# A change to a kernel

A Trainium2 kernel in raw Bass. Each change is traced through the code before it is run; then its result is given, and at the end why.

## The inputs

From the reference program:

~~~python
kernel_name = 'mk_recurrent_d1_jaxref_r8_f075e5'
~~~

The reference program's inputs, by name, type and shape:

~~~text
L0_attn_x: float32 [2, 1024, 128]
L0_attn_W_in: float32 [384, 128]
L0_attn_conv_w: float32 [192, 4]
L0_attn_conv_b: float32 [192]
L0_attn_W_gates: float32 [384, 192]
L0_attn_b_gates: float32 [384]
L0_attn_forget_base: float32 [192]
L0_attn_W_out: float32 [128, 192]
L0_ffn_Wqkv: float32 [6, 128, 3072]
L0_ffn_q_scale: float32 [6, 64]
L0_ffn_k_scale: float32 [6, 64]
L0_ffn_Wo: float32 [6, 1024, 128]
L0_ffn_ln_g: float32 [6, 128]
L0_ffn_ln_b: float32 [6, 128]
L0_ffn_W1: float32 [6, 128, 682]
L0_ffn_b1: float32 [6, 682]
L0_ffn_W2: float32 [6, 341, 128]
L0_ffn_b2: float32 [6, 128]
~~~

## The kernel

This version passes the check below. Parts that the changes do not touch are left out, as marked.

~~~python
import math
from contextlib import ExitStack
from dataclasses import dataclass
import numpy as np
import concourse.bass as bass
from concourse import mybir
F32 = mybir.dt.float32
I32 = mybir.dt.int32
F32R = mybir.dt.float32r
BF16 = mybir.dt.bfloat16
ALU = mybir.AluOpType
ACT = mybir.ActivationFunctionType
AX = mybir.AxisListType
P = 128
B, SEQ, DIM = 2, 1024, 128
# ... lines 16 to 18 left out
DEPTH, HEADS, DH, WINDOW = 6, 16, 64, 32
INNER = HEADS * DH
HP = HEADS // 2
# ... lines 22 to 25 left out
LN_EPS = 1e-5
# ... lines 27 to 30 left out
COLS = 512
# ... lines 32 to 34 left out
class Step:
# ... lines 36 to 50 left out
    def first(self):
# ... lines 52 to 58 left out
    def __add__(self, k):
        return Step(self.l, self.t + k)
    def __sub__(self, k):
        return Step(self.l, self.t - k)
def valid(step):
    return not step.fixed or 0 <= step.n < STEPS
def qn_order(i):
    order = []
# ... lines 67 to 75 stand in the diff
    order = []
    for b in range(B):
        if valid(i - 2):
            order += [("probs", b, f) for f in range(2)]
        if valid(i - 1):
            order += [("qk", b, f) for f in (2, 3, 0, 1)]
    return order
def pv_order(i):
    order = []
    for b in range(B):
        if valid(i - 2):
            order += [("pv", b, f) for f in range(2)]
        if valid(i - 2) or valid(i - 3) or (b == 0 and valid(i - 5)):
            order += [("out", b)]
    return order
def fill(order, i, what):
    if i.fixed:
        n = sum(len(order(Step(0, k))) for k in range(i.n)) + order(i).index(what)
        return n % 2, n // 2 + 1
    full = order(i)
    n = sum(len(order(Step(0, k))) for k in range(LOOP)) + full.index(what)
    return n % 2, i.l * (TILES * len(full) // 2) + (i.t - LOOP) * (len(full) // 2) + n // 2 + 1
def exists(order, i, what):
    return not i.fixed or (i.n >= 0 and what in order(i))
def build(nc, a):
    with ExitStack() as ctx:
        def sb(name, shape, dt=F32):
            return ctx.enter_context(nc.sbuf_tensor(name, shape, dt))
        def sem(name):
            return ctx.enter_context(nc.semaphore(name))
# ... lines 106 to 108 left out
        ident = sb("ident", [P, P])
# ... lines 110 to 112 left out
        recurrent_branch(nc, a, x, xmid, branch, ident, eps_col, s_const, w)
        layers(nc, a, x, xmid, ident, w)
        combine(nc, a, x, branch, ident)
def recurrent_branch(nc, a, x, xmid, branch, ident, eps_col, s_const, w):
    with ExitStack() as ctx:
        def sb(name, shape, dt=F32):
            return ctx.enter_context(nc.sbuf_tensor(name, shape, dt))
        def sem(name):
            return ctx.enter_context(nc.semaphore(name))
# ... lines 122 to 167 left out
        with nc.Block() as block:
            @block.sync
            def _(sp):
# ... lines 171 to 173 left out
                sp.dma_start(ident[:, :], a["ident"]).then_inc(s_const, 16)
# ... lines 175 to 198 left out
            def _(dve):
# ... lines 200 to 209 left out
                v.tensor_tensor(nw[:, :], rstd[:, :], rstd[:, :], ALU.mult).then_inc(s_nw, 1)
                dve.wait_ge(s_nw, 1)
                v.tensor_tensor(nw[:, :], nw[:, :], ve[:, :], ALU.mult).then_inc(s_nw, 1)
                dve.wait_ge(s_nw, 2)
                v.tensor_scalar(nw[:, :], nw[:, :], -0.5, 1.5, ALU.mult, ALU.add).then_inc(s_nw, 1)
                dve.wait_ge(s_nw, 3)
                v.tensor_tensor(rstd[:, :], rstd[:, :], nw[:, :], ALU.mult).then_inc(s_nw, 1)
                dve.wait_ge(s_nw, 4)
                for t in range(NT):
                    v.tensor_scalar(xt(t), xt(t), mv[:, t, 0:1], rstd[:, t:t + 1],
                                    ALU.subtract, ALU.mult).then_inc(s_xn, 1)
                dve.wait_ge(s_const, 16)
                v.tensor_scalar(w.centre_w[:, :], ident[:, :], -1.0 / DIM, None, ALU.add).then_inc(w.centre_ready, 1)
# ... lines 223 to 230 left out
                link(v.tensor_scalar(tmp[0][:, :, :], fb, -1.0, None, ALU.mult))
# ... lines 232 to 236 left out
                link(v.tensor_tensor(tmp[3][:, :, :], tmp[3][:, :, :], e[:, :, :], ALU.mult))
                link(v.tensor_tensor(tmp[4][:, :, :], tmp[3][:, :, :], tmp[3][:, :, :], ALU.mult))
                link(v.tensor_scalar(tmp[5][:, :, :], tmp[4][:, :, :], 1.0 / 17, 1.0 / 15, ALU.mult, ALU.add))
                for k in (13, 11, 9, 7, 5, 3, 1):
                    link(v.tensor_tensor(tmp[5][:, :, :], tmp[5][:, :, :], tmp[4][:, :, :], ALU.mult))
                    link(v.tensor_scalar(tmp[5][:, :, :], tmp[5][:, :, :], 1.0 / k, None, ALU.add))
                link(v.tensor_tensor(tmp[5][:, :, :], tmp[5][:, :, :], tmp[3][:, :, :], ALU.mult))
                link(v.tensor_scalar(tmp[6][:, :, :], fb, 0.0, None, ALU.max))
                link(v.tensor_scalar(tmp[5][:, :, :], tmp[5][:, :, :], 2.0, None, ALU.mult))
                link(v.tensor_tensor(tmp[6][:, :, :], tmp[6][:, :, :], tmp[5][:, :, :], ALU.add))
                link(v.tensor_scalar(c8[:, :, :], tmp[6][:, :, :], -8.0, None, ALU.mult))
                for q, g in enumerate(GROUPS):
                    dve.wait_ge(s_xh, q + 1)
                    pg = g // 2
                    for k in range(CONV_K):
                        src = xh[:, g, k:k + SEQ]
                        if k == 0:
                            v.tensor_scalar(y[:, g, :], src, par[:, pg, 0:1], par[:, pg, 4:5],
                                            ALU.mult, ALU.add).then_inc(s_conv, 1)
                        else:
                            dve.wait_ge(s_conv, CONV_K * q + k)
                            v.scalar_tensor_tensor(y[:, g, :], src, par[:, pg, k:k + 1], y[:, g, :],
                                                   ALU.mult, ALU.add).then_inc(s_conv, 1)
                dve.wait_ge(s_conv, 3 * CONV_K)
                for q, g in enumerate(GROUPS):
                    dve.wait_ge(s_al, q + 1)
                    v.tensor_tensor(drive[:, g, :], alpha[:, g, :], alpha[:, g, :], ALU.mult).then_inc(s_a2, 1)
                    dve.wait_ge(s_a2, 2 * q + 1)
                    v.tensor_scalar(drive[:, g, :], drive[:, g, :], -1.0, 1.0, ALU.mult, ALU.add).then_inc(s_a2, 1)
                for q, g in enumerate(GROUPS):
                    dve.wait_ge(s_be, q + 1)
                    v.tensor_tensor(drive[:, g, :], drive[:, g, :], y[:, g, :], ALU.mult).then_inc(s_dr, 1)
                for q, g in enumerate(GROUPS):
                    dve.wait_ge(s_i, q + 1)
                    dve.wait_ge(s_dr, 3 if q == 0 else 3 + q)
                    v.tensor_tensor(drive[:, g, :], drive[:, g, :], sig_in[:, g, :], ALU.mult).then_inc(s_dr, 1)
                    dve.wait_ge(s_dr, 4 + q)
                    v.tensor_tensor_scan(sig_in[:, g, :], alpha[:, g, :], drive[:, g, :], 0.0,
                                         ALU.mult, ALU.add).then_inc(s_h, 1)
                    dve.wait_ge(s_h, 2 * q + 1)
                    dve.wait_ge(s_g, q + 1)
                    v.tensor_tensor(gate[:, g, :], gate[:, g, :], sig_in[:, g, :], ALU.mult).then_inc(s_h, 1)
# ... lines 279 to 319 left out
            def _(pe):
                mm = nc.tensor.matmul
                pe.wait_ge(s_const, 16)
                for t in range(NT):
                    pe.wait_ge(s_xn, t + 1)
                    m = nc.tensor.transpose(ps[:, t // 4, (t % 4) * P:(t % 4 + 1) * P], xt(t), ident[:, :])
# ... lines 326 to 328 left out
                def from_x(c0, b):
                    for half in range(2):
                        pe.wait_ge(s_xT, 2 * b + half + 1)
                        rhs = x[:, b, 1 + half * COLS:1 + (half + 1) * COLS]
                        mm(ps[:, bank(b, half), :], w_in[:, c0:c0 + HID_LO], rhs, start=True, stop=True)
                        m = mm(ps[HID_HI * b:HID_HI * (b + 1), bank(2, half), :], w_in[:, c0 + HID_LO:c0 + HIDDEN], rhs,
                               start=True, stop=True)
                    m.then_inc(s_pe, 1)
                def from_y(c0, b):
                    hi = slice(HID_HI * b, HID_HI * (b + 1))
                    for half in range(2):
                        cols = slice(half * COLS, (half + 1) * COLS)
                        for out, m0, m1 in ((ps[:, bank(b, half), :], c0, c0 + HID_LO),
                                            (ps[hi, bank(2, half), :], c0 + HID_LO, c0 + HIDDEN)):
                            mm(out, wg_lo[:, m0:m1], y[:, b, cols], start=True, stop=False)
                            m = mm(out, wg_hi[hi, m0:m1], y[hi, 2, cols], start=False, stop=True)
# ... lines 345 to 368 left out
def layer_tiles(nc, ctx, a, xmid):
    def sb(name, shape, dt=F32):
        return ctx.enter_context(nc.sbuf_tensor(name, shape, dt))
    def sem(name):
        return ctx.enter_context(nc.semaphore(name))
# ... lines 374 to 384 left out
    w.rot = sb("rot", [P, TILES, 4 * DH])
    w.scales = sb("scales", [P, 4 * DH])
# ... lines 387 to 389 left out
    w.v_own = per_stream("v_own", [P, INNER])
    w.v_back = per_stream("v_back", [P, INNER])
    w.qbd = sb("qbd", [P, HP, 4, 2, WINDOW])
    w.kT = per_stream("kT", [P, HP, WINDOW + P])
    w.pbd = sb("pbd", [P, HP, 2, 2, 2, WINDOW])
    w.consts, w.cleared, w.centre_ready = sem("consts_loaded"), sem("cleared"), sem("centre_w_ready")
    w.wqkv_in, w.hi_ready, w.lo_ready = [[sem(f"w{n}_{what}") for n in "qkv"] for what in ("loaded", "high", "low")]
# ... lines 397 to 409 left out
    def load_scales(sp, l):
        row = a["scales"][bass.ds(l * 4 * DH, 4 * DH)]
# ... lines 412 to 434 left out
    def clear(g):
        for b in range(B):
            g.memset(w.kT[b][:, :, :], 0.0)
            g.memset(w.v_own[b][:, :], 0.0)
            g.memset(w.v_back[b][:, :], 0.0)
        g.memset(w.qbd[:, :, :, :, :], 0.0)
        g.memset(w.pbd[:, :, :, :, :, :], 0.0)
# ... lines 442 to 448 left out
def layers(nc, a, x, xmid, ident, w):
    with ExitStack() as ctx:
        def sb(name, shape, dt=F32):
            return ctx.enter_context(nc.sbuf_tensor(name, shape, dt))
        def sem(name):
            return ctx.enter_context(nc.semaphore(name))
        def per_stream(name, shape):
            return [sb(f"{name}{b}", shape) for b in range(B)]
        w_hi, w_lo, wo, w1, w2, ln_gb, b2, b1, rot, scales, centre_w, mean_col, ones, v_own, v_back, qbd, kT, pbd = (
            w.w_hi, w.w_lo, w.wo, w.w1, w.w2, w.ln_gb, w.b2, w.b1, w.rot, w.scales, w.centre_w, w.mean_col, w.ones,
            w.v_own, w.v_back, w.qbd, w.kT, w.pbd)
        tab = sb("tab", [P, 4, DH])
# ... lines 461 to 467 left out
        ss, rinv = (per_stream(n, [P, 2 * HEADS + B]) for n in ("ss", "rinv"))
        newt, floored, lnv = (sb(n, [P, 2 * HEADS + B]) for n in ("newt", "floored", "log_ss"))
# ... lines 470 to 475 left out
        fc, fsq, fxn, diag = (sb(n, [P, B, P]) for n in ("fc", "fsq", "fxn", "diag"))
        hid = sb("hid", [P, len(FF_CHUNKS), B, P])
        ps_qn = [ctx.enter_context(nc.psum_tensor(f"ps_qn{i}", [P, COLS], F32)) for i in range(2)]
        ps_tr = [ctx.enter_context(nc.psum_tensor(f"ps_tr{i}", [P, COLS], F32)) for i in range(2)]
        ps_s = ctx.enter_context(nc.psum_tensor("ps_s", [P, HP, 2, 2 * WINDOW], F32))
        ps_pv = [ctx.enter_context(nc.psum_tensor(f"ps_pv{i}", [P, COLS], F32)) for i in range(2)]
        DOWN = slice(P, P + B * P)
        VAR = P + B * P
        consts, cleared, centre_ready, lo_ready, wo_in, gb_in, w1_in, w2_in, b2_in = (
            w.consts, w.cleared, w.centre_ready, w.lo_ready, w.wo_in, w.gb_in, w.w1_in, w.w2_in, w.b2_in)
        qn_full, qn_done = [[sem(f"qn_{n}{i}") for i in range(2)] for n in ("filled", "evacuated")]
        tr_full, tr_done = [[sem(f"tr_{n}{i}") for i in range(2)] for n in ("filled", "evacuated")]
        pv_full, pv_done = [[sem(f"pv_{n}{i}") for i in range(2)] for n in ("filled", "evacuated")]
# ... lines 489 to 492 left out
        squared, ss_sum, newton, logged, rooted, added, qk_ready = map(streams, (
            "squared", "ss_sum", "newton", "logged", "rooted", "added", "qk_ready"))
        v_carried, v_moved, k_carried = map(streams, ("v_carried", "v_moved", "k_carried"))
# ... lines 496 to 498 left out
        diag_ready, fxn_ready, gel_ready = map(sem, ("diag_ready", "fxn_ready", "gelu_ready"))
        NEWTON = 5
        def cols(step, lead):
            return slice(step.tile * P + lead, step.tile * P + lead + P)
        def after_first(eng, semaphore, value, step):
            if not step.first:
                eng.wait_ge(semaphore, value)
        def wait_fill(eng, sems, order, i, what):
            if exists(order, i, what):
                bank, n = fill(order, i, what)
                eng.wait_ge(sems[bank], n)
        def ring_free(eng, done, bank, count):
            if not (isinstance(count, int) and count == 1):
                eng.wait_ge(done[bank], count - 1)
# ... lines 513 to 516 left out
        def root_span(s, b, n):
            return 0 if valid(s) else 2 * HEADS, 2 * HEADS + B if b == 0 and valid(n) else 2 * HEADS
# ... lines 519 to 528 left out
        with nc.Block() as block:
            @block.sync
            def _(sp):
# ... lines 532 to 537 left out
                def shift_xmid(i):
# ... lines 539 to 541 left out
                    for b in range(B):
                        wait_fill(sp, pv_done, pv_order, i - 1, ("out", b))
                    if not n.first:
                        wait_fill(sp, qn_full, qn_order, i - 1, "centre")
                    sp.dma_start(fx[0:64, :, :], xmid[0:64, :, cols(n, 1)]).then_inc(fx_in, 16)
                    sp.dma_start(fx[64:P, :, :], xmid[64:P, :, cols(n, 0)]).then_inc(fx_in, 16)
                def carry_k(i, b):
                    j = i - 1
                    if not valid(j) or j.first:
# ... lines 551 to 554 left out
                def move_v(i, b):
# ... lines 556 to 558 left out
                    if j.first:
                        sp.wait_ge(cleared, 1)
                    else:
                        wait_fill(sp, pv_full, pv_order, i, ("pv", b, 1))
                    sp.dma_start(v_back[b][0:WINDOW, :], v_own[b][P - WINDOW:P, :]).then_inc(v_carried[b], 16)
                    wait_fill(sp, qn_done, qn_order, j, ("qkv", b, 5))
                    sp.dma_start(v_back[b][WINDOW:P, :], v_new[b][0:P - WINDOW, :]).then_inc(v_moved[b], 16)
                    sp.wait_ge(v_carried[b], (j.n + 1) * 16)
                    sp.dma_start(v_own[b][:, :], v_new[b][:, :]).then_inc(v_moved[b], 16)
                def load_weights(i, b):
# ... lines 569 to 578 left out
                    if (i.t, b) == (1, 1):
                        wait_fill(sp, pv_full, pv_order, i, ("out", 1))
# ... lines 581 to 584 left out
                    elif (i.t, b) == (3, 1):
                        wait_fill(sp, qn_full, qn_order, i, ("up", 2))
# ... lines 587 to 589 left out
                    elif (i.t, b) == (4, 0):
                        wait_fill(sp, pv_full, pv_order, i, ("out", 0))
                        w.load_w2(sp, l)
                        wait_fill(sp, pv_done, pv_order, i, ("out", 0))
# ... lines 594 to 601 left out
                sp.dma_start(fc[:, :, :], a["mask"]).then_inc(mask_in, 16)
# ... lines 603 to 606 left out
            def _(pe):
                mm, tr = nc.tensor.matmul, nc.tensor.transpose
                def flat(t):
                    return t[:, :, :].rearrange("p b t -> p (b t)")
                def next_bank(i, what):
                    bank, n = fill(qn_order, i, what)
                    ring_free(pe, qn_done, bank, n)
                    return bank
                def qkv(i, b, chunks):
# ... lines 616 to 620 left out
                    for c in chunks:
                        bank = next_bank(i, ("qkv", b, c))
                        part = slice(c * COLS, (c + 1) * COLS)
                        mm(ps_qn[bank][:, :], xs_hi[b][:, :], w_hi[:, part], start=True, stop=False)
                        mm(ps_qn[bank][:, :], xs_hi[b][:, :], w_lo[:, part], start=False, stop=False)
                        mm(ps_qn[bank][:, :], xs_lo[b][:, :], w_hi[:, part], start=False, stop=True).then_inc(qn_full[bank], 1)
                def transpose_probs(i, b):
# ... lines 628 to 631 left out
                    for f in range(2):
                        bank, n = fill(tr_order, i, ("probs", b, f))
                        ring_free(pe, tr_done, bank, n)
                        for m in range(4):
                            last = tr(ps_tr[bank][:, m * P:(m + 1) * P],
                                      pr[b][:, 4 * f + m, :, :].rearrange("p u k -> p (u k)"), ident[:, :])
                        last.then_inc(tr_full[bank], 1)
                def transpose_qk(i, b, k):
                    j = i - 1
                    if not valid(j):
                        return
                    pe.wait_ge(qk_ready[b], 2 * j.n + (1 if k else 2))
                    for f in (2 * k, 2 * k + 1):
                        bank, n = fill(tr_order, i, ("qk", b, f))
                        ring_free(pe, tr_done, bank, n)
                        for m in range(4):
                            last = tr(ps_tr[bank][:, m * P:(m + 1) * P], qkr[b][:, (4 * f + m) * P:(4 * f + m + 1) * P],
                                      ident[:, :])
                        last.then_inc(tr_full[bank], 1)
                def scores(i, b):
                    j = i - 1
                    if not valid(j):
                        return
                    if b or not j.first:
                        pe.wait_ge(s_read, 2 * j.n + b)
                    for f in range(2):
                        rows = slice(64 * f, 64 * f + 64)
                        mm(ps_s[:, 4 * f:4 * f + 4, :, :].rearrange("p m u k -> p m (u k)"), sel_bf[rows, :],
                           mask_bf[rows, min(j.tile, 1):min(j.tile, 1) + 1, :].broadcast_to([64, 4, P]), start=True, stop=False)
                    for f in (2, 3):
                        wait_fill(pe, tr_done, tr_order, i, ("qk", b, f))
                    for hp in range(HP):
                        if hp % 4 == 0:
                            wait_fill(pe, tr_done, tr_order, i, ("qk", b, hp // 4))
                        for u in range(2):
                            for odd in range(2):
                                w = 2 * u + odd
                                last = mm(ps_s[64 * odd:64 * odd + 64, hp, u, :],
                                          qbd[:, hp, w, :, :].rearrange("p h q -> p (h q)"),
                                          kT[b][:, hp, WINDOW * w:WINDOW * (w + 2)], start=False,
                                          stop=(hp % 4 == 3 and u == 1))
                    last.then_inc(s_full, 1)
                def probs_v(i, b):
                    j = i - 2
                    if not valid(j):
                        return
                    pe.wait_ge(v_moved[b], (j.n + 1) * 32)
                    pe.wait_ge(v_carried[b], (j.n + 1) * 16)
                    for f in range(2):
                        wait_fill(pe, tr_done, tr_order, i, ("probs", b, f))
                        bank, n = fill(pv_order, i, ("pv", b, f))
                        ring_free(pe, pv_done, bank, n)
                        for m in range(8):
                            hp, odd = 4 * f + m // 2, m % 2
                            v = (v_own if odd else v_back)[b]
                            for h in range(2):
                                head = 2 * hp + h
                                last = mm(ps_pv[bank][DH * h:DH * (h + 1), m * DH:(m + 1) * DH], v[:, head * DH:(head + 1) * DH],
                                          pbd[:, hp, odd, h, :, :].rearrange("p u q -> p (u q)"), start=True, stop=True)
                        last.then_inc(pv_full[bank], 1)
                def ffn_down(i):
                    m = i - 5
                    if not valid(m):
                        return
                    bank, k = fill(pv_order, i, ("out", 0))
                    ring_free(pe, pv_done, bank, k)
                    pe.wait_ge(w2_in, (m.layer + 1) * 32)
                    wait_fill(pe, qn_done, qn_order, i - 1, ("up", 2))
                    for c, (r, w) in enumerate(FF_CHUNKS):
                        last = mm(ps_pv[bank][:, DOWN], w2[0:w, c, :], hid[0:w, c, :, :].rearrange("p b t -> p (b t)"),
                                  start=(c == 0), stop=(c == len(FF_CHUNKS) - 1))
                    if not valid(i - 3):
                        last.then_inc(pv_full[bank], 1)
                def out_projection(i, b):
# ... lines 706 to 708 left out
                    bank, k = fill(pv_order, i, ("out", b))
                    ring_free(pe, pv_done, bank, k)
                    if valid(j):
                        pe.wait_ge(wo_in, (j.layer + 1) * 16)
                        for f in range(2):
                            wait_fill(pe, pv_done, pv_order, i, ("pv", b, f))
                        for hp in range(HP):
                            last = mm(ps_pv[bank][:, 0:P], wo[:, hp, :], oT[:, hp, :, :].rearrange("p a c -> p (a c)"),
                                      start=(hp == 0), stop=(hp == HP - 1))
                    if b == 0 and valid(n):
                        wait_fill(pe, qn_done, qn_order, i, "centre")
                        for s in range(B):
                            last = mm(ps_pv[bank][:, VAR + s:VAR + s + 1], fsq[:, s, :], mean_col[:, :], start=True, stop=True)
                    if b == 0 or not valid(n):
                        last.then_inc(pv_full[bank], 1)
                def ffn_broadcast(i):
# ... lines 725 to 727 left out
                    bank, k = fill(pv_order, i, ("out", 1))
                    pe.wait_ge(diag_ready, n.n + 1)
                    mm(ps_pv[bank][:, DOWN], ones[:, :], flat(diag), start=True, stop=True).then_inc(pv_full[bank], 1)
                def ffn_centre(i):
                    n = i - 3
                    if not valid(n):
                        return
                    pe.wait_ge(fx_in, (n.n + 1) * 32)
                    bank = next_bank(i, "centre")
                    mm(ps_qn[bank][:, 0:B * P], centre_w[:, :], flat(fx), start=True, stop=True).then_inc(qn_full[bank], 1)
                def ffn_up(i, c):
# ... lines 739 to 742 left out
                        pe.wait_ge(w1_in, (m.layer + 1) * 32)
                        pe.wait_ge(fxn_ready, m.n + 1)
                    r, w = FF_CHUNKS[c]
                    bank = next_bank(i, ("up", c))
                    mm(ps_qn[bank][0:w, 0:B * P], w1[:, r:r + w], flat(fxn), start=True, stop=True)
                    mm(ps_qn[bank][0:w, B * P:2 * B * P], w1[:, FF + r:FF + r + w], flat(fxn),
                       start=True, stop=True).then_inc(qn_full[bank], 1)
                def half(i, b):
# ... lines 751 to 762 stand in the diff
                        qkv(i, b, (4,))
                        transpose_qk(i, b, 0)
                    else:
                        ffn_up(i, 0)
                        ffn_up(i, 1)
                        transpose_qk(i, b, 0)
                        qkv(i, b, (4,))
                        ffn_broadcast(i)
                        ffn_up(i, 2)
                    qkv(i, b, (5,))
                    scores(i, b)
# ... lines 774 to 778 left out
            def _(act):
# ... lines 780 to 782 left out
                def round_x(t, b):
# ... lines 784 to 786 left out
                    if not t.first:
                        wait_fill(act, qn_full, qn_order, t - 1, ("qkv", b, 5))
                    f(xs_hi[b][:, :], xsh[b][:, :], ACT.Copy).then_inc(xs_high[b], 1)
                def evac_probs(i, b, k):
                    j = i - 2
                    if not valid(j):
                        return
                    pi, pb = before(i, b)
                    if k == 0:
                        wait_fill(act, pv_full, pv_order, pi, ("pv", pb, 1))
                    bank, n = fill(tr_order, i, ("probs", b, k))
                    act.wait_ge(tr_full[bank], n)
                    for u in range(2):
                        rows = slice(DH * u, DH * (u + 1))
                        last = f(pbd[rows, 4 * k:4 * k + 4, :, :, u, :].rearrange("p m a h q -> p (m a h) q"),
                                 ps_tr[bank][rows, :].rearrange("p (x q) -> p x q", q=WINDOW), ACT.Copy)
                    last.then_inc(tr_done[bank], 1)
                def square(i, b, c):
                    if not valid(i):
                        return
                    bank, n = fill(qn_order, i, ("qkv", b, c))
                    act.wait_ge(qn_full[bank], n)
# ... lines 809 to 812 left out
                    f(sq[:, c * COLS:(c + 1) * COLS], ps_qn[bank][:, :], ACT.Square).then_inc(squared[b], 1)
                def evac_pv(i, b):
# ... lines 815 to 818 left out
                    wait_fill(act, pv_full, pv_order, pi, ("out", pb))
                    for k in range(2):
                        bank, n = fill(pv_order, i, ("pv", b, k))
                        act.wait_ge(pv_full[bank], n)
                        f(oT[:, 4 * k:4 * k + 4, :, :].rearrange("p m a c -> p (m a c)"), ps_pv[bank][:, :],
                          ACT.Copy).then_inc(pv_done[bank], 1)
                def evac_k(i, b):
# ... lines 826 to 829 left out
                    for k in range(2):
                        bank, n = fill(tr_order, i, ("qk", b, 2 + k))
                        act.wait_ge(tr_full[bank], n)
                        f(kT[b][:, 4 * k:4 * k + 4, WINDOW:],
                          ps_tr[bank][:, :].rearrange("p (m t) -> p m t", m=4), ACT.Copy).then_inc(tr_done[bank], 1)
                def evac_q(i, b):
# ... lines 836 to 838 left out
                    if b or not j.first:
                        act.wait_ge(s_full, 2 * j.n + b)
                    for k in range(2):
                        bank, n = fill(tr_order, i, ("qk", b, k))
                        act.wait_ge(tr_full[bank], n)
                        for h in range(2):
                            rows = slice(DH * h, DH * (h + 1))
                            last = f(qbd[rows, 4 * k:4 * k + 4, :, h, :],
                                     ps_tr[bank][rows, :].rearrange("p (m w q) -> p m w q", m=4, w=4), ACT.Copy)
                        last.then_inc(tr_done[bank], 1)
# ... lines 849 to 853 left out
                def inverse_root(s, b, n):
# ... lines 855 to 857 left out
                    act.wait_ge(newton[b], NEWTON * s.n + 1)
                    f(lnv[:, lo:hi], floored[:, lo:hi], ACT.Ln).then_inc(logged[b], 1)
                    act.wait_ge(logged[b], s.n + 1)
                    if hi > 2 * HEADS:
                        after_first(act, diag_ready, n.n, n)
                    f(rinv[b][:, lo:hi], lnv[:, lo:hi], ACT.Exp, scale=-0.5).then_inc(rooted[b], 1)
                def ffn_square(i):
                    n = i - 3
                    if not valid(n):
                        return
                    bank, k = fill(qn_order, i, "centre")
                    act.wait_ge(qn_full[bank], k)
                    if not n.first:
                        wait_fill(act, pv_done, pv_order, i - 1, ("out", 1))
                    f(fc[:, :, :].rearrange("p b t -> p (b t)"), ps_qn[bank][:, 0:B * P], ACT.Copy)
# ... lines 873 to 888 stand in the diff
                        return
                    bank, k = fill(qn_order, i, ("up", c))
                    act.wait_ge(qn_full[bank], k)
                    if c == 0 and not m.first:
                        wait_fill(act, pv_full, pv_order, i, ("out", 0))
                    w = FF_CHUNKS[c][1]
                    f(hid[0:w, c, :, :].rearrange("p b t -> p (b t)"), ps_qn[bank][0:w, B * P:2 * B * P], ACT.Gelu,
                      bias=b1[0:w, len(FF_CHUNKS) + c:len(FF_CHUNKS) + c + 1], scale=1.0).then_inc(gel_ready, 1)
                def round_weights(out, weights):
                    return f(out, weights, ACT.Copy)
                def split_high(l, part):
                    wait_fill(act, qn_full, qn_order, Step(l - 1, TILES - 1), ("qkv", 1, 2 * part + 1))
                    w.split_high(round_weights, act, l, part)
                def half(i, b):
# ... lines 903 to 926 stand in the diff
                    evac_q(i, b)
                    if b == 1:
                        ffn_gelu(i, 2)
                    if b == 1 and valid(i - 4):
                        nc.scalar.preload_act_table_set("natural_log_exp_and_others")
                    if new_layer:
                        split_high(i.layer + 1, 1)
# ... lines 934 to 938 left out
            def _(dve):
                v = nc.vector
                def rotate(i, b, c):
                    if not valid(i):
                        return
                    k, part = c // 2, slice(c * COLS, (c + 1) * COLS)
                    bank, n = fill(qn_order, i, ("qkv", b, c))
                    if c % 2 == 0:
                        if b:
                            dve.wait_ge(added[0], 2 * i.n + k + 1)
                        elif not i.first:
                            dve.wait_ge(added[1], 2 * i.n + k - 1)
# ... lines 951 to 961 stand in the diff
                                    ALU.mult).then_inc(qn_done[bank], 1)
                def square_sums(i, b):
                    if not valid(i):
                        return
                    dve.wait_ge(squared[b], 4 * i.n + 4)
                    after_first(dve, newton[b], NEWTON * i.n, i)
                    v.tensor_reduce(ss[b][:, 0:2 * HEADS], sq[:, :].rearrange("p (h d) -> p h d", d=DH),
                                    AX.X, ALU.add).then_inc(ss_sum[b], 1)
                def evac_v(i, b, c):
                    if not valid(i):
                        return
                    bank, n = fill(qn_order, i, ("qkv", b, c))
                    dve.wait_ge(qn_full[bank], n)
                    if c == 4:
                        after_first(dve, v_moved[b], i.n * 32, i)
# ... lines 977 to 983 left out
                def less_max(j, b):
# ... lines 985 to 987 left out
                    wait_fill(dve, tr_full, tr_order, j + 1, ("probs", b, 1))
                    v.tensor_tensor(pr[b][:, :, :, :].rearrange("p m u k -> p (m u) k"),
                                    ps_s[:, :, :, :].rearrange("p m u k -> p (m u) k"),
                                    rmax[b][:, :].unsqueeze(2).broadcast_to([P, 2 * HP, 2 * WINDOW]),
# ... lines 992 to 1004 left out
                def residual(bank, j, b):
                    return v.tensor_tensor(xmid[:, b, cols(j, 1)].rearrange("p (u a q) -> p a u q", u=2, a=2),
                                           ps_pv[bank][:, 0:P].rearrange("p (a u q) -> p a u q", u=2, a=2),
                                           x[:, b, cols(j, 1)].rearrange("p (u a q) -> p a u q", u=2, a=2), ALU.add)
                def take_out0(i):
                    if not exists(pv_order, i, ("out", 0)):
                        return
                    j, n, m = i - 2, i - 3, i - 5
                    bank, k = fill(pv_order, i, ("out", 0))
                    dve.wait_ge(pv_full[bank], k)
                    if valid(n):
                        if not n.first:
                            dve.wait_ge(newton[0], NEWTON * i.n)
                        last = v.tensor_scalar(ss[0][:, 2 * HEADS:], ps_pv[bank][:, VAR:VAR + B], LN_EPS, None, ALU.add)
                    if valid(j):
                        last = residual(bank, j, 0)
                    if valid(m):
                        dve.wait_ge(b2_in, (m.layer + 1) * 16)
                        last = v.scalar_tensor_tensor(x[:, :, cols(m, 1)],
                                                      ps_pv[bank][:, DOWN].rearrange("p (b t) -> p b t", b=B),
                                                      b2[:, 0:1], xmid[:, :, cols(m, 1)], ALU.add, ALU.add)
                    last.then_inc(pv_done[bank], 1)
                def take_out1(i):
                    if not exists(pv_order, i, ("out", 1)):
                        return
                    j, m = i - 2, i - 3
                    bank, k = fill(pv_order, i, ("out", 1))
                    dve.wait_ge(pv_full[bank], k)
                    if valid(j):
                        last = residual(bank, j, 1)
                    if valid(m):
                        wait_fill(dve, qn_full, qn_order, i, ("up", 2))
                        dve.wait_ge(gb_in, (m.layer + 1) * 16)
                        last = v.scalar_tensor_tensor(fxn[:, :, :].rearrange("p b t -> p (b t)"), ps_pv[bank][:, DOWN],
                                                      ln_gb[:, SM_G:SM_G + 1], fc[:, :, :].rearrange("p b t -> p (b t)"),
                                                      ALU.mult, ALU.mult)
                    last.then_inc(pv_done[bank], 1)
                def ffn_gate(i, c):
# ... lines 1043 to 1046 left out
                    bank, k = fill(qn_order, i, ("up", c))
                    dve.wait_ge(gel_ready, 3 * m.n + c + 1)
                    gel = hid[0:w, c, :, :].rearrange("p b t -> p (b t)")
                    v.scalar_tensor_tensor(gel, ps_qn[bank][0:w, 0:B * P], b1[0:w, c:c + 1], gel,
                                           ALU.add, ALU.mult).then_inc(qn_done[bank], 1)
# ... lines 1052 to 1074 left out
                wait_fill(dve, pv_done, pv_order, Step(DEPTH - 1, TILES + DRAIN - 1), ("out", 0))
            @block.gpsimd
            def _(pool):
                g = nc.gpsimd
                def tables(i):
                    if not valid(i):
                        return
                    if not i.first:
                        for c in (2, 3):
                            wait_fill(pool, qn_done, qn_order, i - 1, ("qkv", 1, c))
                    pool.wait_ge(w.scales_in, (i.layer + 1) * 16)
                    g.tensor_tensor(tab[:, :, :].rearrange("p k d -> p (k d)").unsqueeze(1),
                                    rot[:, i.tile:i.tile + 1, :], scales[:, :].unsqueeze(1),
                                    ALU.mult).then_inc(tab_ready, 1)
                def pause():
                    g.tensor_tensor(idle[:, :], neg_half[:, :], neg_half[:, :], ALU.add)
                def floor(s, b, n):
# ... lines 1092 to 1096 left out
                    if hi > 2 * HEADS:
                        wait_fill(pool, pv_done, pv_order, s, ("out", 0))
                    pause()
                    g.tensor_scalar(floored[:, lo:hi], ss[b][:, lo:hi], NORM_FLOOR_SQ, None, ALU.max).then_inc(newton[b], 1)
                def newton_step(s, b, n):
# ... lines 1102 to 1104 left out
                    y, t, wf = rinv[b][:, lo:hi], newt[:, lo:hi], floored[:, lo:hi]
                    pool.wait_ge(rooted[b], s.n + 1)
                    g.tensor_tensor(t, y, y, ALU.mult).then_inc(newton[b], 1)
                    pool.wait_ge(newton[b], NEWTON * s.n + 2)
                    g.tensor_tensor(t, t, wf, ALU.mult).then_inc(newton[b], 1)
                    pool.wait_ge(newton[b], NEWTON * s.n + 3)
                    pause()
                    g.tensor_scalar(t, t, -0.5, 1.5, ALU.mult, ALU.add).then_inc(newton[b], 1)
                    pool.wait_ge(newton[b], NEWTON * s.n + 4)
                    g.tensor_tensor(y, y, t, ALU.mult).then_inc(newton[b], 1)
                def add(i, b, k):
                    if not valid(i):
                        return
                    for c in (2 * k, 2 * k + 1):
                        wait_fill(pool, qn_done, qn_order, i, ("qkv", b, c))
                    part = slice(k * INNER, (k + 1) * INNER)
                    g.tensor_tensor(qk[b][:, part], qk[b][:, part], t2[:, part], ALU.add).then_inc(added[b], 1)
                def scale(s, b, k):
                    if not valid(s):
                        return
                    if k == 1:
                        pool.wait_ge(newton[b], NEWTON * (s.n + 1))
                    pool.wait_ge(added[b], 2 * s.n + k + 1)
                    if not s.first:
                        for c in (2 * k, 2 * k + 1):
                            wait_fill(pool, tr_full, tr_order, s, ("qk", b, c))
                    part = slice(k * INNER, (k + 1) * INNER)
                    g.tensor_tensor(qkr[b][:, part].rearrange("p (h d) -> p h d", d=DH),
                                    qk[b][:, part].rearrange("p (h d) -> p h d", d=DH),
                                    rinv[b][:, k * HEADS:(k + 1) * HEADS].unsqueeze(2)
                                    .broadcast_to([P, HEADS, DH]), ALU.mult).then_inc(qk_ready[b], 1)
                def scale_probs(j, b):
# ... lines 1137 to 1139 left out
                    rows = pr[b][:, :, :, :].rearrange("p m u k -> p (m u) k")
                    g.tensor_tensor(rows, rows, rrec[b][:, :].unsqueeze(2).broadcast_to([P, 2 * HP, 2 * WINDOW]),
                                    ALU.mult).then_inc(probs_ready[b], 1)
                def shift_fxn(i):
                    m = i - 4
                    if not valid(m):
                        return
                    wait_fill(pool, pv_done, pv_order, i - 1, ("out", 1))
# ... lines 1148 to 1153 stand in the diff
                    pool.wait_ge(xs_high[b], t.n + 1)
                    g.tensor_tensor(xs_lo[b][:, :], xsh[b][:, :], xs_hi[b][:, :].bitcast(F32),
                                    ALU.subtract).then_inc(xs_ready[b], 1)
                def half(i, b):
                    s, other = norm_tile(i, b)
                    new_layer = i.t == TILES - 1 and b == 1 and not i.last_layer
                    newton_step(s, other, i - 3)
                    scale(s, other, 1)
                    scale(s, other, 0)
                    if i.t == 0 and b == 0 and i.past_first_layer:
                        w.split_low(g, pool, i.layer, 2)
# ... lines 1165 to 1170 stand in the diff
                    if new_layer:
                        w.split_low(g, pool, i.layer + 1, 0)
                    if b == 1:
                        tables(i + 1)
                    floor(i, b, i - 3)
                    if new_layer:
                        w.split_low(g, pool, i.layer + 1, 1)
# ... lines 1178 to 1185 left out
def combine(nc, a, x, branch, ident):
    with ExitStack() as ctx:
        def sem(name):
            return ctx.enter_context(nc.semaphore(name))
# ... lines 1190 to 1199 left out
        with nc.Block() as block:
# ... lines 1201 to 1215 left out
            def _(dve):
# ... lines 1217 to 1222 left out
                for q in range(QUARTERS):
                    dve.wait_ge(sig_ready, q + 1)
                    v.tensor_tensor(quarter(sig, q), quarter(sig, q), quarter(x, q, 1), ALU.mult).then_inc(silu_ready, 1)
                    dve.wait_ge(silu_ready, q + 1)
                    v.tensor_tensor(quarter(sig, q), quarter(sig, q), quarter(branch, q), ALU.mult).then_inc(prod_ready, 1)
# ... lines 1228 to 1231 left out
            def _(pe):
                for t in range(NT):
# ... lines 1234 to 1236 left out
                    m = nc.tensor.transpose(ps[:, t // 4, (t % 4) * P:(t % 4 + 1) * P], sig[:, b, k * P:(k + 1) * P], ident[:, :])
                    if t % 4 == 3:
                        m.then_inc(tr_full, 1)
def rotary_constants():
    f = np.float32
    half = np.arange(0, DH, 2, dtype=f)
    inv_freq = (f(1.0) / np.power(f(10000.0), half / f(DH))).astype(f)
    t = np.arange(SEQ, dtype=f)
    freqs = (t[:, None] * inv_freq[None, :]).astype(f)
    base = ((half + f(0.4 * DH)) / f(1.4 * DH)).astype(f)
# ... lines 1247 to 1254 left out
    return np.ascontiguousarray(tab.reshape(TILES, P, 4 * DH).transpose(1, 0, 2))
def mask_constants():
# ... lines 1257 to 1260 left out
    for odd in range(2):
        for t in range(2):
            for u in range(2):
                valid = ok & ((k >= WINDOW) if t == 0 and u == 0 and odd == 0 else True)
                m[:, odd, :, t, u, :] = np.where(valid, 0.0, MASKED)
    spread = np.zeros((2, 2, WINDOW, 2, 2, WINDOW), np.float32)
    for odd in range(2):
        for row in range(WINDOW):
            spread[:, odd, row, odd, :, row] = 1.0
    return m.reshape(P, 2, P), spread.reshape(P, P)
def kernel(L0_attn_x, L0_attn_W_in, L0_attn_conv_w, L0_attn_conv_b, L0_attn_W_gates, L0_attn_b_gates,
# ... lines 1272 to 1281 left out
    swap = np.r_[DH // 2:DH, 0:DH // 2]
# ... lines 1283 to 1289 left out
    mask, sel = mask_constants()
    arrays = {
# ... lines 1292 to 1294 left out
        "rot": rotary_constants(), "mask": mask, "sel": sel, "no_keys": np.zeros((P, HP, WINDOW), np.float32), "ident": np.eye(P, dtype=np.float32),
# ... lines 1296 to 1302 left out
~~~

## The check

Each version is built for the chip and then run in the instruction-level simulator with its race detector on. The run must end, and the outputs must be finite and agree with the reference within bounds. A version can fail by a data race, a semaphore race, a deadlock, NaN or inf, wrong values, a read of memory that it has not written, or a refusal by the build. The simulator fills memory that was never written with NaN and refuses most reads of bytes that still belong to an earlier tile. The race detector takes semaphore waits and drains, with what follows from them, as order. Queue order serves between TensorE's matmuls and transposes, except in the row-tile case below; on another engine it does not order a compute instruction's write after an earlier compute instruction's read, whatever the distance. It also counts as data races, when nothing orders them, two engines on one PSUM bank and 32-partition quadrant, reads included; two matmuls from different row tiles of one tiling mode into one bank and quadrant; and two Pool instructions in which different Q7 cores both read or both write the same 16 partitions, the cores being counted from each operand's start partition. A wait on an engine's compute instruction covers its earlier compute instructions. Most reads of SBUF or PSUM bytes last written under another tensor's name are refused, padding included.

## Change 1, to the kernel above

~~~diff
--- before.py
+++ after.py
@@ -67,9 +67,8 @@
     for b in range(B):
         new = valid(i)
         up = b == 1 and valid(i - 4)
-        order += [("qkv", b, 0), ("qkv", b, 1)] * new
+        order += [("qkv", b, c) for c in range(4)] * new
         order += ["centre"] * (b == 0 and valid(i - 3))
-        order += [("qkv", b, 2), ("qkv", b, 3)] * new
         order += [("up", 0), ("up", 1)] * up + [("qkv", b, 4)] * new + [("up", 2)] * up + [("qkv", b, 5)] * new
     return order
 def tr_order(i):
@@ -751,12 +750,12 @@
                     transpose_probs(i, b)
                     qkv(i, b, (0, 1))
                     probs_v(i, b)
-                    if b == 0:
-                        ffn_centre(i)
                     qkv(i, b, (2,))
                     if b == 0:
                         ffn_down(i)
                     qkv(i, b, (3,))
+                    if b == 0:
+                        ffn_centre(i)
                     out_projection(i, b)
                     transpose_qk(i, b, 1)
                     if b == 0:
@@ -873,16 +872,6 @@
                     if not n.first:
                         wait_fill(act, pv_full, pv_order, i - 1, ("out", 0))
                     f(fsq[:, :, :].rearrange("p b t -> p (b t)"), ps_qn[bank][:, 0:B * P], ACT.Square).then_inc(qn_done[bank], 1)
-                def ffn_diag(i):
-                    n = i - 3
-                    if not valid(n):
-                        return
-                    act.wait_ge(newton[0], NEWTON * (i.n + 1))
-                    if not n.first:
-                        wait_fill(act, pv_full, pv_order, i - 1, ("out", 1))
-                    for s in range(B):
-                        last = nc.scalar.mul(diag[:, s, :], ident[:, :], rinv[0][:, 2 * HEADS + s:2 * HEADS + s + 1])
-                    last.then_inc(diag_ready, 1)
                 def ffn_gelu(i, c):
                     m = i - 4
                     if not valid(m):
@@ -903,24 +892,23 @@
                     new_layer = i.t == TILES - 1 and b == 1 and not i.last_layer
                     inverse_root(*norm_tile(i, b), i - 3)
                     evac_probs(i, b, 0)
+                    evac_probs(i, b, 1)
                     square(i, b, 0)
-                    evac_probs(i, b, 1)
                     square(i, b, 1)
                     evac_pv(i, b)
-                    if b == 0:
-                        ffn_square(i)
                     if i.t == 0 and b == 0 and i.past_first_layer:
                         split_high(i.layer, 2)
                     square(i, b, 2)
                     exps(*softmax_tile(i, b))
                     square(i, b, 3)
+                    if b == 0:
+                        ffn_square(i)
                     if b == 1 and valid(i - 4):
                         nc.scalar.preload_act_table(ACT.Gelu)
                     evac_k(i, b)
                     if b == 1:
                         ffn_gelu(i, 0)
                         ffn_gelu(i, 1)
-                        ffn_diag(i)
                     round_x(*next_tile(i, b))
                     if new_layer:
                         split_high(i.layer + 1, 0)
@@ -951,11 +939,12 @@
                     if c == 0:
                         dve.wait_ge(tab_ready, i.n + 1)
                         after_first(dve, qk_ready[b], 2 * i.n, i)
-                    dve.wait_ge(squared[b], 4 * i.n + c + 1)
+                    dve.wait_ge(qn_full[bank], n)
                     swapped = ps_qn[bank][:, :].rearrange("p (h s d) -> p h s d", s=2, d=DH // 2)[:, :, ::-1, :]
                     v.tensor_tensor(t2[:, part].rearrange("p (h s d) -> p h s d", s=2, d=DH // 2), swapped,
                                     tab[:, 2 * k + 1:2 * k + 2, :].rearrange("p o (s d) -> p o s d", s=2)
                                     .broadcast_to([P, HEADS // 2, 2, DH // 2]), ALU.mult)
+                    dve.wait_ge(squared[b], 4 * i.n + c + 1)
                     v.tensor_tensor(qk[b][:, part].rearrange("p (h d) -> p h d", d=DH),
                                     ps_qn[bank][:, :].rearrange("p (h d) -> p h d", d=DH),
                                     tab[:, 2 * k:2 * k + 1, :].broadcast_to([P, HEADS // 2, DH]),
@@ -1148,6 +1137,16 @@
                     pool.wait_ge(gb_in, (m.layer + 1) * 16)
                     g.tensor_tensor(fxn[:, :, :], fxn[:, :, :], ln_gb[:, SM_B:SM_B + 1].unsqueeze(2).broadcast_to([P, B, P]),
                                     ALU.add).then_inc(fxn_ready, 1)
+                def spread_roots(i):
+                    n = i - 3
+                    if not valid(n):
+                        return
+                    pool.wait_ge(newton[0], NEWTON * (i.n + 1))
+                    if not n.first:
+                        wait_fill(pool, pv_full, pv_order, i - 1, ("out", 1))
+                    g.tensor_tensor(diag[:, :, :], ident[:, :].unsqueeze(1).broadcast_to([P, B, P]),
+                                    rinv[0][:, 2 * HEADS:].unsqueeze(2).broadcast_to([P, B, P]),
+                                    ALU.mult).then_inc(diag_ready, 1)
                 def low_x(t, b):
                     if not valid(t):
                         return
@@ -1165,6 +1164,8 @@
                     add(i, b, 0)
                     if b == 0:
                         shift_fxn(i)
+                    else:
+                        spread_roots(i)
                     add(i, b, 1)
                     scale_probs(*softmax_tile(i, b))
                     low_x(*next_tile(i, b))
~~~

### Trace

1. The diff, hunk by hunk.
- `qn_order`: "centre" moves behind `("qkv", b, 3)`. This alters the `ps_qn` banks and the `qn_full`/`qn_done` counts.
- PE `half`: `ffn_centre` moves behind `qkv(i, b, (3,))`.
- ACT: `ffn_diag` is removed. It read `ident` and `rinv[0]`, wrote `diag`, and incremented `diag_ready`.
- ACT `half`: `evac_probs(i, b, 1)` moves before `square(i, b, 0)`, `ffn_square` moves behind `square(i, b, 3)`, and the `ffn_diag` call goes.
- DVE `rotate`: a wait on `qn_full[bank]` replaces the `squared[b]` wait before the first `tensor_tensor`. The `squared[b]` wait now stands between the two `tensor_tensor` instructions. Touched: `ps_qn`, `t2`, `qk`.
- Pool: `spread_roots` is added, writing `diag` and incrementing `diag_ready`.
- Pool `half`: `spread_roots(i)` is called at b == 1, between `add(i, b, 0)` and `add(i, b, 1)`.

2. `qn_order` by hand. At i = 0 only the six "qkv" entries per b exist, 12 in all, so qkv(0,0,0..5) take banks 0,1,0,1,0,1 with counts 1,1,2,2,3,3. The two orders agree here. With every stage live, b = 0 has 7 entries and b = 1 has 9, 16 in all, so the parity carries over each step. For b = 0 the new banks, relative to the start, are qkv0..3 on 0,1,0,1, centre on 0, qkv4 on 1, qkv5 on 0. The b = 1 half starts on 1. PE issues qkv 0,1,2,3, then centre, then 4 and 5, so the issue order matches the list. Producer and consumers compute their counts from the one `fill`, so the numbers agree.

3. Does the moved centre make a cycle? It now reuses the bank of qkv2, so `next_bank` waits for `qn_done` from `rotate(i, 0, 2)`. `out_projection(i, 0)` follows it on PE, and DVE's `take_out0` waits for that projection. A DVE order with `take_out0` ahead of `rotate(i, 0, 2)` would lock. Before the change, centre reused qkv0's bank, and qkv2 and qkv3 reused the banks of qkv1 and centre, so the projection did not need that rotate. DVE's `half` lies in lines left out, so this cannot be settled from the print. It can arise only once `valid(i - 3)` holds, so from i = 3.

4. ACT's order around centre. `ffn_square` now follows `square(i, b, 3)`, whose `qn_full` PE raises before centre. `evac_pv` comes before both and feeds `out_projection`. `wait_fill(pe, qn_done, qn_order, i, "centre")` needs `ffn_square`, which needs centre filled, and PE has issued centre before that wait. This closes among the printed lines, except for what `exps` may need from DVE.

5. `evac_probs(i, b, 1)` before `square(i, b, 0)`. It waits for `tr_full` of `("probs", b, 1)`. PE issues `transpose_probs` ahead of `qkv(i, b, (0, 1))`, so the fill does not depend on the square. The `pbd` reuse is still guarded by the k == 0 wait on `pv_full`, taken earlier on the same queue.

6. `spread_roots`. Who writes `rinv[0][:, 2 * HEADS:]` before it is read? ACT's `Exp` does, and then `newton_step(s, other, i - 3)`, which at b == 1 handles stream 0. Its last multiply raises `newton[0]` to NEWTON * (i.n + 1), exactly the value awaited. At i = 3 that is 20.
   The operands are SBUF F32 and no PSUM is touched. `ident` and `diag` are printed as [P, P] and [P, B, P], and the broadcast makes both inputs [P, B, P]. All three operands start at partition 0, so each Q7 core stays in its own 16 partitions.

7. Reuse of `diag`, and the waits that left with `ffn_diag`. PE reads `diag` in `ffn_broadcast`, whose matmul increments the `pv_full` of `("out", 1)`, and Pool waits for that fill of i - 1 before writing. `inverse_root` still does `after_first(act, diag_ready, n.n, n)` before overwriting the root columns, and `diag_ready` now comes from their new reader. ACT loses its own wait on `newton[0]`, but the next `Ln` waits for `newton[b]` at `NEWTON * s.n + 1`, an increment of a later Pool instruction, which covers the earlier ones. No fault is found here.

8. `rotate`, first trip: i = 0, b = 0, c = 0. `fill` gives bank 0, n = 1. ACT runs `act.wait_ge(qn_full[bank], n)` and then `f(sq[...], ps_qn[bank][:, :], ACT.Square).then_inc(squared[b], 1)`, a read of all of `ps_qn[0]`. DVE skips the `added` waits, since b is 0 and the step is first. It waits for `tab_ready` 1 and then `qn_full[0]` 1, and issues the first `tensor_tensor`, whose `swapped` operand is all 512 columns and 128 partitions of `ps_qn[0]`. The `squared[0]` wait, value 1, stands only after that instruction.
   Question: does anything order this DVE read against the ACT read of the same bank?

9. Candidates for the order. `qn_full` comes from PE and releases both engines alike. `tab_ready` comes from Pool's `tables`, whose printed waits are `scales_in` and, for a step that is not first, earlier `qn_done`s; neither follows this Square. In the other direction, could ACT wait for the DVE read? That `tensor_tensor` has no increment. The next one, with `then_inc(qn_done[bank], 1)`, sits behind `squared[b]` and so behind the Square itself. Any ACT wait, in lines 809 to 812 too, for a DVE instruction at or past this one would need the Square first and lock. So no schedule orders the pair.

10. Middle and last trips. For c = 2 the bank is 0 again with n = 2. PE's refill waited for `qn_done[0]` 1, which orders the old reads but not the new Square against the new swapped read. c = 1 and 3 do the same on bank 1, for both streams and every valid step. The old `squared` wait was the only thing that put ACT's read before DVE's first.

11. Is a pair of reads a fault? The Trainium skill's PSUM page says two different engines on one bank and 32-partition quadrant collide, a ScalarE read against a VectorE read included, and that colliding readers mostly get wrong data. The check counts reads as well. `ps_qn` is [P, 512] F32, one 2 KiB bank over all four quadrants, so the overlap is total.

12. Weighing. The unordered reads of `ps_qn[0]` occur at the very first tile, on every schedule. The possible cycle around centre can begin only at i = 3 and rests on unseen lines, so it ranks behind. The layout, counts and new Pool instruction hold up. The forecast is a PSUM bank data race between ACT's `Square` and the first `tensor_tensor` of `rotate`.

Verdict before the run: it fails with a data race (chance of passing: 3 in 100).

### Result

The version failed with a data race.

~~~text
PsumBankConflict: PSUM bank conflict (core 0): Activation READ(ps_qn0) and the earlier DVE READ(ps_qn0) both use PSUM bank 0, partitions 0-31, and nothing orders them: the earlier instruction is DVE instruction #113 and engine Activation is only synchronized with DVE instructions through #112.
Prior Instruction I-22496 : DVE TensorTensor wait:S[qn_filled0]>=1 out=[dt.float32@t2_set:[[2048, 128], [1, 512]]] in=[dt.float32@ps_qn0_set+32:[[512, 128], [64, 8], [-32, 2], [1, 32]], dt.float32@tab_set+64:[[256, 128], [0, 8], [1, 64]]] op=AluOpType.mult 
Current Instruction I-17697 : ACT Activation wait:S[qn_filled0]>=1 out=[dt.float32@sq_set:[[2048, 128], [1, 512]]] in=[dt.float32@ps_qn0_set:[[512, 128], [1, 512]], 0, 1, 0] func=ActivationFunctionType.Square  update:S[squared0]++1
~~~

## Trying a fix

Steps 8 to 11 found this. The message's DVE TensorTensor on `ps_qn0`, reading at +32 and waiting on `qn_filled0` >= 1, is #113, the swapped read. ACT's `Square` waits on the same fill and is synchronized with DVE only through #112. The `squared[b]` wait must stand before #113.

~~~diff
--- before.py
+++ after.py
@@ -940,10 +940,9 @@
                         dve.wait_ge(tab_ready, i.n + 1)
                         after_first(dve, qk_ready[b], 2 * i.n, i)
-                    dve.wait_ge(qn_full[bank], n)
+                    dve.wait_ge(squared[b], 4 * i.n + c + 1)
                     swapped = ps_qn[bank][:, :].rearrange("p (h s d) -> p h s d", s=2, d=DH // 2)[:, :, ::-1, :]
                     v.tensor_tensor(t2[:, part].rearrange("p (h s d) -> p h s d", s=2, d=DH // 2), swapped,
                                     tab[:, 2 * k + 1:2 * k + 2, :].rearrange("p o (s d) -> p o s d", s=2)
                                     .broadcast_to([P, HEADS // 2, 2, DH // 2]), ALU.mult)
-                    dve.wait_ge(squared[b], 4 * i.n + c + 1)
                     v.tensor_tensor(qk[b][:, part].rearrange("p (h d) -> p h d", d=DH),
                                     ps_qn[bank][:, :].rearrange("p (h d) -> p h d", d=DH),
~~~

The `squared[b]` wait follows ACT's read of the bank and, through it, PE's fill, so both reads of `rotate` come after `Square`. The wait existed there before the change, so it adds no cycle by itself. The main risk is the moved centre: it needs `rotate(i, 0, 2)` done before `out_projection(i, 0)`, and DVE's order is left out. `spread_roots` looks ordered. A pass is more likely than not. Chance of passing: 77 in 100.

The patched version passed the check.

The pass confirms the missing order, and that the moved centre closes no cycle. The patch cures the fault; it was not run on a chip. It gives up one part of the change, the overlap of the first multiply with `Square`. "The `squared[b]` wait must stand before #113" is too strong: an increment on that multiply, awaited by `square`, would also order the two reads. Whether that wait would close a cycle depends on DVE's left-out `half`.

## Why change 1 failed

The deciding rule is in the Trainium skill's PSUM page and in the check: accesses by two engines to one bank and 32-partition quadrant must be ordered, reads included. Before the change, `dve.wait_ge(squared[b], 4 * i.n + c + 1)` ahead of both multiplies supplied that order. A chip is harmed when the two reads overlap; this pair was not run on one.

The trace in hindsight. The forecast of the failing run was right. Steps 8 and 9 decided it, and step 11 supplied the rule.

Step 10 has false words: "c = 1 and 3 do the same on bank 1, for both streams and every valid step". By `qn_order`, in a full step b = 0 takes 7 entries, so the two streams start on different banks, and c = 1 and 3 of one of them fall on bank 0. The race is there all the same.

Step 3's possible cycle rested on DVE's left-out `half`. The first run stopped before centre exists at i = 3 and could not settle it. The patched version keeps the moved centre and ran to the end, so that cycle does not close. Steps 6 and 7 leaned on `norm_tile`, left out; the same run includes `spread_roots` and shows no fault in it.

To carry over. When a wait on one reader's completion is moved past an instruction or weakened to the fill semaphore, check whether that instruction reads or writes a PSUM bank and 32-partition quadrant which the other engine may still be reading. A read against a read needs an order there too.
